# A change to a kernel

A Trainium2 kernel in raw Bass. Each change is traced through the code before it is run; then its result is given, and at the end why.

## The inputs

From the reference program:

~~~python
kernel_name = 'mk_vit_tower_d1_tok_img768_r4_30b605'
~~~

The reference program's inputs, by name, type and shape:

~~~text
x: float32 [64, 3, 128, 128]
L0_tok_Wq: float32 [64, 768, 192]
L0_tok_bq: float32 [64, 192]
L0_tok_Wk: float32 [64, 768, 192]
L0_tok_bk: float32 [64, 192]
L0_tok_Wv: float32 [64, 768, 192]
L0_tok_bv: float32 [64, 192]
L0_tok_ln_g: float32 [192]
L0_tok_ln_b: float32 [192]
L0_tok_p1_w: float32 [768, 192]
L0_tok_p1_b: float32 [192]
L0_tok_w0: float32 [192, 768]
L0_tok_b0: float32 [768]
L0_tok_w1: float32 [768, 768]
L0_tok_b1: float32 [768]
L0_tok_w2: float32 [768, 768]
L0_tok_b2: float32 [768]
L0_tok_w3: float32 [768, 768]
L0_tok_b3: float32 [768]
L0_tok_w4: float32 [768, 192]
L0_tok_b4: float32 [192]
L0_tok_p2_w: float32 [192, 192]
L0_tok_p2_b: float32 [192]
L0_attn_ln_in_g: float32 [192]
L0_attn_ln_in_b: float32 [192]
L0_attn_Wk: float32 [768, 192]
L0_attn_Wv: float32 [768, 192]
L0_attn_Wq: float32 [768, 192]
L0_attn_km_w1: float32 [48, 192]
L0_attn_km_b1: float32 [48]
L0_attn_km_w2: float32 [768, 48]
L0_attn_km_b2: float32 [768]
L0_attn_vm_w1: float32 [48, 192]
L0_attn_vm_b1: float32 [48]
L0_attn_vm_w2: float32 [768, 48]
L0_attn_vm_b2: float32 [768]
L0_attn_qm_w1: float32 [48, 192]
L0_attn_qm_b1: float32 [48]
L0_attn_qm_w2: float32 [768, 48]
L0_attn_qm_b2: float32 [768]
L0_attn_lnk_g: float32 [64]
L0_attn_lnk_b: float32 [64]
L0_attn_lnv_g: float32 [64]
L0_attn_lnv_b: float32 [64]
L0_attn_lnq_g: float32 [64]
L0_attn_lnq_b: float32 [64]
L0_attn_Wo: float32 [192, 768]
L0_attn_lr_scale: float32 [12]
L0_attn_Wg: float32 [192, 192]
L0_attn_bg: float32 [192]
L0_ffn_W1: float32 [128, 192]
L0_ffn_b1: float32 [128]
L0_ffn_W2: float32 [192, 128]
L0_ffn_b2: float32 [192]
L0_ffn_Wo: float32 [192, 192]
L0_ffn_bo: float32 [192]
L0_ffn_gamma: float32 [192]
L0_ffn_beta: float32 [192]
~~~

## The kernel

This version passes the check below. Parts that the changes do not touch are left out, as marked.

~~~python
import concourse.bass as bass
from concourse import mybir
from contextlib import ExitStack
F32 = mybir.dt.float32
F32R = mybir.dt.float32r
ALU = mybir.AluOpType
ACT = mybir.ActivationFunctionType
AX = mybir.AxisListType.X
P = 128
BATCH = 64
NPATCH = 64
INF = 768
CH = INF // P
ATT = 192
HALF = ATT // 2
HID = 768
HC = HID // P
PAIRS = NPATCH // 2
TILES = BATCH // 2
HEADS = 12
HD = 64
KD = HEADS * HD
ALL = 3 * KD
GROUPS = ALL // HD
MOD = ATT // 4
R2 = ATT - P
AUG = R2 + MOD + 1
INNER = 128
BLK = 16
NBLK = P // BLK
SEQ = 64
BPS = SEQ // BLK
HH = HEADS // 2
BLK_PITCH = BLK * SEQ + BLK
HEAD_PITCH = NBLK * BLK_PITCH
EPS = 1e-5
PIECE_BANK = (0, 1, 0, 7, 7, 7)
PIECES = [(0, 512, 0), (512, 256, 0), (768, 256, 1), (1024, 512, 1), (1536, 512, 2), (2048, 256, 2)]
SIGNALS = """
 first_in0 first_in1 first_in2 chain_in1 chain_in2 last_in par_in cw_in bt_mm bt_copied bt_ready eff_mm eff_ready ffn_mm ffn_cols ffn_ready lr_exp
 lr_ready ones_set cw_step cw_ready wx_in0 wx_in1
 bias_in0 bias_in1 h_out0 h_out1 qkv_done qk_mm v_mm qk_copied v_copied tqk_mm qkT_ready scores_mm rmax_ready
 nmax_ready expP_ready pt_mm pt_copied attn_mm attn_ready bstat_ready bvar_ready bvareps_ready brstd_ready bhat_ready
 att_ready attT_mm attT_copied proj_mm zmax_ready zneg_ready zexp_ready zrec_ready h_ready
 att_bias_ready powers_set probs_zero prec_ready region_ready fold_ready fold_mm
 hp_in0 hp_in1 cstat_ready cvar_ready c1 c2 c3 c4 c5 crstd_ready x_ready xh_ready xT_mm xlin_copied xgate_copied
# ... lines 47 to 55 left out
    def __init__(self, it, u, off=0):
        self.n = it * 2 + (u - off)
        self.half = it + (u - off) // 2
        self.par = (u - off) % 2
        self.known = isinstance(it, int)
    def inside(self, count):
        return not self.known or 0 <= self.n < count
    def after(self, back):
        return not self.known or self.n >= back
def pipeline(engine, count, depth, step):
    lead = depth
    for s in range(2 * lead):
        step(s // 2, s % 2)
    with engine.Fori(lead, count // 2) as it:
        step(it, 0)
        step(it, 1)
    for s in range(count, count + depth):
        step(s // 2, s % 2)
def build(nc, d, out):
    with ExitStack() as ctx:
        def sb(name, shape, dt=F32):
            return ctx.enter_context(nc.sbuf_tensor(name, shape, dt))
        S = {n: ctx.enter_context(nc.semaphore(n)) for n in SIGNALS}
        PS = ctx.enter_context(nc.psum_tensor("PS", [P, 8, 512], F32))
        n_dram = nc.dram_tensor("n_scratch", (HEADS * HEAD_PITCH,), F32, kind="Internal").ap()
        i_dram = nc.dram_tensor("i_scratch", (HEADS, NBLK, BLK, BLK), F32, kind="Internal").ap()
        h_dram = nc.dram_tensor("h_scratch", (BATCH, NPATCH, ATT), F32, kind="Internal").ap()
        cst = sb("cst", [P, 2 * P + 3 * SEQ + 2])
        ident = cst[:, 0:P]
        mask_n, mask_a, mask_e = [cst[:, P + i * SEQ:P + (i + 1) * SEQ] for i in range(3)]
        head_ones = cst[:, P + 3 * SEQ:P + 3 * SEQ + 2]
        same_head = cst[:, P + 3 * SEQ + 2:2 * P + 3 * SEQ + 2]
        vecs = sb("vecs", [P, 16])
        lnv_g, lnv_b, half_g, shift = [vecs[:, i:i + 1] for i in range(11, 15)]
        lnin_g1, lnin_g2, lnin_b1, lnin_b2 = [vecs[:, i:i + 1] for i in range(4)]
        lnk_g, lnk_b, lnq_g, lnq_b = [vecs[:, i:i + 1] for i in range(4, 8)]
        ffn_b1 = vecs[:, 8:9]
        att_bias = sb("att_bias", [HALF, 4])
        mod_bias = sb("mod_bias", [P, 3])
        tok_g = sb("tok_g", [P, ATT])
        gamma = sb("gamma", [P, ATT])
        beta = sb("beta", [P, ATT])
        ffn_bias = sb("ffn_bias", [P, ATT])
        ffn_b2 = sb("ffn_b2", [HALF, 2])
        ffn_b2w = sb("ffn_b2w", [HALF, 2, P])
        ffn_mean = sb("ffn_mean", [P, 4])
        lrs = sb("lrs", [P, HEADS + HH])
        lr = sb("lr", [P, HEADS + HH])
        beta_h = sb("beta_h", [P, HEADS + HH])
        spread = sb("spread", [P, P])
        p1w = sb("p1w", [P, CH, ATT])
        weff1 = sb("weff1", [HALF, ATT])
        weff2 = sb("weff2", [HALF + 1, ATT])
        mod1a = sb("mod1a", [P, 3 * MOD])
        mod1b = sb("mod1b", [R2, 3 * MOD])
        gate_a = sb("gate_a", [P, ATT])
        gate_b = sb("gate_b", [R2 + 1, ATT])
        wo = sb("wo", [P, HEADS // 2, ATT])
        ffn1a = sb("ffn1a", [P, INNER])
        ffn1b = sb("ffn1b", [R2, INNER])
        ffn_w2 = sb("ffn_w2", [HALF, 2, INNER])
        ffn_wo = sb("ffn_wo", [HALF, 2, ATT])
        ffn2 = sb("ffn2", [INNER, ATT])
        cw_hi = sb("cw_hi", [P, 2, ALL], F32R)
# ... lines 120 to 183 left out
        x_aug = part("second", P, 4, P)
# ... lines 185 to 195 left out
        ksq = part("second", P, HH, P)
        norm = part("second", P, 6, HEADS)
# ... lines 198 to 224 left out
        block = ctx.enter_context(nc.Block())
        def settled(engine):
            engine.nop(nofuse=True)
        def need(engine, signal, count):
            if count > 0:
                engine.wait_ge(S[signal], count)
        def upto(n, per=1, part=None):
            return min(per * n + (per if part is None else part), per * TILES)
        def live(n):
            return 0 <= n < TILES
        @block.sync
        def _(sp):
            small = [(cst[:, :], d["consts"]), (vecs[:, 0:9], d["vecs"]), (vecs[0:R2, 9:11], d["vecs2"]),
                     (att_bias[:, :], d["att_bias"]), (mod_bias[R2:R2 + MOD, :], d["mod_bias"]),
                     (tok_g[:, :], d["tok_g"].to_broadcast([P, ATT])), (gamma[:, :], d["gamma"].to_broadcast([P, ATT])),
                     (beta[:, :], d["beta"].to_broadcast([P, ATT])), (ffn_bias[:, :], d["bo"].to_broadcast([P, ATT])),
                     (ffn_b2[:, :], d["ffn_b2"]), (vecs[:, 11:13], d["lnv"]), (lrs[:, HEADS:], d["lr_pairs"]),
                     (lrs[:, 0:HEADS], d["lr_scale"].to_broadcast([P, HEADS])),
                     (chain_b[:, :, :], d["chain_b"]), (p2a[:, :], d["p2"][0:HALF]), (p2b[:, :], d["p2"][HALF:ATT + 1]),
                     (b4r[HALF:HALF + 1, :], d["b4"]), (ffn_w2[:, :, :], d["ffn_w2"]), (ffn_wo[:, :, :], d["ffn_wo"]),
                     (p1w[:, :, :], d["p1_w"])]
            for g in range(3):
                pair = slice(2 * g, 2 * g + 2)
                sp.dma_start(bt[0][:, pair, :], d["w0T"][:, pair, :]).then_inc(S[f"first_in{g}"], 16)
                sp.dma_start(chain_w[0][:, pair, :], d["w1"][:, pair, :]).then_inc(S[f"first_in{g}"], 16)
# ... lines 250 to 252 left out
            def load_biases(t):
                if t.after(2):
                    sp.wait_ge(S["attn_ready"], t.n - 1)
                    settled(sp)
                sp.dma_start(qk_bias[t.par][:, :, :], d["bqk"][t.n]).then_inc(S[f"bias_in{t.par}"], 16)
                for e in range(2):
                    sp.dma_start(bv[t.par][e * 64:e * 64 + 64, :], d["bv"][t.n, e].to_broadcast([64, ATT]))\
                      .then_inc(S[f"bias_in{t.par}"], 16)
            def load_pair(t):
                for j, (name, used_by) in enumerate((("Wq", "qk_mm"), ("Wk", "qk_mm"), ("Wv", "v_mm"))):
                    if t.after(2) and j != 1:
                        sp.wait_ge(S[used_by], t.n - 1)
                        settled(sp)
                    sp.dma_start(wt[t.par][:, :, j, :, :], d[name].rearrange("m e p c a -> m p e c a")[t.n])\
                      .then_inc(S[f"wx_in{t.par}"], 16)
                if t.after(2):
                    sp.wait_ge(S["qkv_done"], t.n - 1)
                    settled(sp)
                sp.dma_start(xt[t.par][:, :, :], d["x"][t.n]).then_inc(S[f"wx_in{t.par}"], 16)
            def store_h(t):
                sp.wait_ge(S["h_ready"], t.n + 1)
                settled(sp)
                for e in range(2):
                    sp.dma_start(h_dram.rearrange("b (m e) f -> m e b f", e=2)[t.n, e], hb[t.par][e * 64:e * 64 + 64, :])\
                      .then_inc(S[f"h_out{t.par}"], 16)
# ... lines 278 to 291 left out
            def step_b(it, u):
                t = Step(it, u)
                if t.inside(PAIRS):
                    load_pair(t)
                t = Step(it, u, 1)
                if t.inside(PAIRS):
                    load_biases(t)
                c2 = Step(it, u, 4)
                if c2.after(0):
                    store_h(c2)
# ... lines 302 to 313 left out
            def load_h(dst, signal, n):
                sp.dma_start(dst[n % 2][:, :], h_tiles[n]).then_inc(S[f"{signal}{n % 2}"], 16)
            def store_result(m):
                sp.wait_ge(S["res_ready"], m + 1)
                settled(sp)
                sp.dma_start(out_tiles[m], res[m % 2][:, :]).then_inc(S[f"out{m % 2}"], 16)
            def scatter_inverse(k):
                sp.wait_ge(S["d_ready"], k + 1)
                need(sp, "scatter_done", k * NBLK * 16)
                settled(sp)
                sp.dma_start(i_dram.rearrange("h b c t -> (h b) c t"), inv[:, :, :]).then_inc(S["inv_stored"], 16)
                sp.wait_ge(S["inv_stored"], (k + 1) * 16)
                need(sp, "y_mm", k)
                settled(sp)
                for b in range(NBLK):
                    at = b % BPS * BLK
                    sp.dma_start(dT[b * BLK:b * BLK + BLK, :, at:at + BLK],
                                 i_dram[:, b].rearrange("h c t -> c h t")).then_inc(S["scatter_done"], 16)
            def gather_blocks(j):
                sp.wait_ge(S["n_ready"], 4 * j + 4)
                need(sp, "gather_done", 16 * j)
                settled(sp)
                for e in range(2):
                    rows = bass.AP(n_dram.tensor, e * BPS * BLK_PITCH, [[SEQ, SEQ], [HEAD_PITCH, HEADS], [1, SEQ]])
                    sp.dma_start(rows, nmat[j % 2][64 * e:64 * e + 64, :, :]).then_inc(S["n_stored"], 16)
                sp.wait_ge(S["n_stored"], (j + 1) * 32)
                need(sp, "d_ready", j)
                settled(sp)
                diagonal = bass.AP(n_dram.tensor, 0, [[BLK_PITCH, NBLK * HEADS], [SEQ, BLK], [1, BLK]])
                sp.dma_start(blocks[:, :, :], diagonal).then_inc(S["gather_done"], 16)
# ... lines 344 to 364 left out
        def _(pe):
            def mm(dst, lhsT, rhs, first=True, last=True):
                return nc.tensor.matmul(dst, lhsT, rhs, start=first, stop=last)
            def chain_out(i):
                return PS[:, i // 2, (i % 2) * (ATT + 1):(i % 2 + 1) * (ATT + 1)]
# ... lines 370 to 401 left out
            def step_b(it, u):
                t, a, c2 = Step(it, u), Step(it, u, 1), Step(it, u, 2)
                new, mid, old = t.inside(PAIRS), a.inside(PAIRS), c2.inside(PAIRS)
                def qk_chunk(c_):
                    for e in range(2):
                        last = mm(PS[64 * e:64 * e + 64, 0, 0:2 * ATT], xt[t.par][:, c_, 64 * e:64 * e + 64],
                                  wt[t.par][:, e, 0:2, c_, :], c_ == 0, c_ == CH - 1)
                    if c_ == CH - 1:
                        last.then_inc(S["qk_mm"], 1)
                def v_chunk(c_):
                    for e in range(2):
                        last = mm(PS[64 * e:64 * e + 64, 1 + t.par, 0:ATT], xt[t.par][:, c_, 64 * e:64 * e + 64],
                                  wt[t.par][:, e, 2, c_, :], c_ == 0, c_ == CH - 1)
                    if c_ == CH - 1:
                        last.then_inc(S["v_mm"], 1)
                def p1_chunk(c_):
                    last = mm(PS[:, 1 + t.par, ATT:2 * ATT], xt[t.par][:, c_, :], p1w[:, c_, :], c_ == 0, c_ == CH - 1)
                    if c_ == CH - 1:
                        last.then_inc(S["qkv_done"], 1)
# ... lines 421 to 445 left out
                if old:
# ... lines 447 to 449 left out
                    nc.tensor.transpose(PS[0:HALF, 7, 0:P], att[:, 0:HALF], ident)
                    nc.tensor.transpose(PS[0:HALF, 7, P:2 * P], att[:, HALF:ATT], ident).then_inc(S["attT_mm"], 1)
                if new:
                    if t.after(2):
# ... lines 454 to 457 left out
                if old:
                    pe.wait_ge(S["attT_copied"], 2 * c2.n + 2)
                    mm(PS[:, 7, 2 * P:2 * P + ATT], attT1[:, :], weff1[:, :], True, False)
                    mm(PS[:, 7, 2 * P:2 * P + ATT], attT2[:, :], weff2[:, :], False, True).then_inc(S["proj_mm"], 1)
                if new:
                    for c_ in range(3, CH):
# ... lines 464 to 466 left out
                if mid:
                    pe.wait_ge(S["expP_ready"], 2 * a.n + 2)
                    if a.after(1):
                        pe.wait_ge(S["pt_copied"], a.n)
                    nc.tensor.transpose(PS[:, 5, 0:P], probs[:, :], ident).then_inc(S["pt_mm"], 1)
                if new:
                    for c_ in range(3, CH):
                        p1_chunk(c_)
                if mid:
                    pe.wait_ge(S["pt_copied"], a.n + 1)
                    pe.wait_ge(S["v_copied"], a.n + 1)
                    if a.after(1):
                        pe.wait_ge(S["attn_ready"], a.n)
                    mm(PS[:, 6, 0:ATT], probsT[:, :], v[a.par][:, :]).then_inc(S["attn_mm"], 1)
            for s in range(2):
                step_b(s // 2, s % 2)
# ... lines 483 to 489 left out
            pe.wait_ge(S["attn_ready"], PAIRS)
            def spread_shift():
                pe.wait_ge(S["fold_ready"], 3)
                pe.wait_ge(S["cw_in"], 160)
                for i in range(HH):
                    last = mm(PS[:, (2, 3, 5)[i // 2], i % 2 * ATT:(i % 2 + 1) * ATT], spread[:, :], wo[:, i, :])
                last.then_inc(S["fold_mm"], 1)
            def turn_x(x, j):
                pe.wait_ge(S["xh_ready"], x + 1)
                need(pe, "norm_copied", upto(j))
                need(pe, "mod_ready", 3 * x)
                for k, src in enumerate((xh, xn)):
                    nc.tensor.transpose(PS[:, 6, 2 * k * P:2 * k * P + P], src[:, 0:P], ident)
                    last = nc.tensor.transpose(PS[0:R2, 6, 2 * k * P + P:2 * k * P + 2 * P], src[:, P:ATT], ident)
                last.then_inc(S["xT_mm"], 1)
            def modifier(x):
                pe.wait_ge(S["xlin_copied"], 2 * x + 2)
                pe.wait_ge(S["xgate_copied"], 2 * x + 2)
                for part, (w, rows) in enumerate(((mod1a, P), (mod1b, R2))):
                    for m in range(3):
                        last = nc.tensor.matmul(PS[R2:R2 + MOD, 6, m * P:(m + 1) * P], w[:, m * MOD:(m + 1) * MOD],
                                                x_aug[0:rows, part, :], start=part == 0 and m == 0, stop=part == 1,
                                                skip_group_check=True)
                last.then_inc(S["mod_mm"], 1)
            def gates(x):
                pe.wait_ge(S["xgate_copied"], 2 * x + 2)
                need(pe, "at_ready", upto(x - 2, 4))
                need(pe, "n_ready", upto(x - 2, 4))
                mm(PS[:, 4, 0:ATT], xg1[:, :], gate_a[:, :], True, False)
                mm(PS[:, 4, 0:ATT], xg2[:, :], gate_b[:, :], False, True).then_inc(S["gate_mm"], 1)
            def project(t, pieces):
                for i in pieces:
# ... lines 522 to 541 left out
            def turn_kq(j):
# ... lines 543 to 549 left out
                need(pe, "f1_ready", upto(j - 3))
                need(pe, "gate_ready", upto(j + 1))
                for m, i, bank, at in [(0, i, 2, i) for i in range(4)] + [(1, i, 4, i) for i in range(4)]\
                        + [(0, 4, 3, 0), (0, 5, 3, 1), (1, 4, 3, 2), (1, 5, 3, 3)]:
                    last = nc.tensor.transpose(PS[:, bank, at * P:(at + 1) * P], kq[:, m * KD + i * P:m * KD + (i + 1) * P], ident)
                    if at == 3:
                        last.then_inc(S["kqT_mm"], 1)
            def key_norms(j):
                pe.wait_ge(S["ksq_ready"], j + 1)
                need(pe, "mod_ready", upto(j + 1, 3))
                for i in range(HH):
                    last = mm(PS[:, 6, 2 * i:2 * i + 2], ksq[:, i, :], head_ones)
                last.then_inc(S["norm_mm"], 1)
            def grams(j, half):
                if half == 0:
                    pe.wait_ge(S["kqT_ready"], 4 * j + 4)
                    need(pe, "outT_ready", upto(j - 2, 2))
                settled(pe)
                for i in (range(4), range(4, 6))[half]:
                    for odd, e, first, count in ((0, 0, 0, 2), (1, 1, 0, 1), (0, 1, 0, 2), (1, 0, 0, 1), (1, 1, 1, 1), (1, 0, 1, 1)):
                        rows = slice(64 * odd, 64 * odd + 64)
                        cols = slice(64 * e, 64 * e + 64)
                        to = 64 * (1 - e if first else e)
                        at = i % 4 * P + first * SEQ
                        last = mm(PS[to:to + 64, 2 + 2 * odd + half, at:at + count * SEQ], kqT[rows, i, 0, cols],
                                  kqT[rows, i, first:first + count, cols])
                last.then_inc(S["ga_mm"], 1)
            def across(dst, lhsT, rhs, stop):
                settled(pe)
                for h in range(HEADS):
                    for e in range(2):
                        rows = slice(64 * e, 64 * e + 64)
                        to = 64 * (1 - e if h % 2 else e)
                        done = nc.tensor.matmul(dst(slice(to, to + 64), h), lhsT[rows, h, :], rhs(rows, h),
                                                start=h < 2, stop=stop, skip_group_check=True)
                return done
            def along(odd, dst, rhs, start, stop):
                settled(pe)
                for h in range(odd, HEADS, 2):
                    for r in range(2):
                        rows = slice(64 * r, 64 * r + 64)
                        done = nc.tensor.matmul(dst(rows, h), eT[rows, h, :], rhs(rows, h),
                                                start=start and h == odd, stop=stop, skip_group_check=True)
                return done
            def by_parity(banks):
                return lambda rows, h: PS[rows, banks[h % 2], h // 2 * HD:(h // 2 + 1) * HD]
            in_f, in_a, in_z = by_parity((0, 1)), by_parity((0, 1)), by_parity((5, 2))
            def cols_of(src):
                return lambda rows, h: src[rows, h * HD:(h + 1) * HD]
            def form_e(k):
                pe.wait_ge(S["scatter_done"], (k + 1) * NBLK * 16)
                pe.wait_ge(S["n_ready"], 4 * k + 4)
                need(pe, "raw_ready", upto(k + 2, 6, 3))
                need(pe, "outT_ready", upto(k - 1, 2))
                across(in_f, nmat[k % 2], lambda rows, h: dT[rows, h, :], True).then_inc(S["f_mm"], 1)
            def start_y(k):
                pe.wait_ge(S["rscale_ready"], k + 1)
                pe.wait_ge(S["et_ready"], 2 * k + 2)
                across(in_a, dT, cols_of(rhs[k % 2]), False).then_inc(S["y_mm"], 1)
            def first_order(k, i):
                pe.wait_ge(S["y_ready"], 2 * k + i + 1)
                along(i, in_a, cols_of(y), False, False).then_inc(S["a1_mm"], 1)
            def second_order(k, i):
                pe.wait_ge(S["c1_ready"], 2 * k + i + 1)
                if i == 0:
                    need(pe, "at_ready", upto(k + 1, 4))
                    need(pe, "n_ready", upto(k + 1, 4))
                along(i, in_z, cols_of(c1), True, True).then_inc(S["z_mm"], 1)
            def third_order(k, i):
                pe.wait_ge(S["z_ready"], 2 * k + i + 1)
                along(i, in_a, cols_of(z), False, True).then_inc(S["a2_mm"], 1)
            def read_out(k):
                pe.wait_ge(S["c_ready"], 2 * k + 2)
                settled(pe)
                for h in range(HEADS):
                    odd = h % 2
                    for e in range(2):
                        r = 1 - e if odd else e
                        rows = slice(64 * r, 64 * r + 64)
                        dst = PS[64 * odd:64 * odd + 64, (1, 5)[e], h // 2 * SEQ:(h // 2 + 1) * SEQ]
                        last = mm(dst, c[rows, h * HD:(h + 1) * HD], amat[k % 2][rows, h, :])
                last.then_inc(S["out_mm"], 1)
            def weigh_out(l):
                pe.wait_ge(S["outT_ready"], 2 * l + 2)
                need(pe, "raw_ready", upto(l + 2, 6))
                need(pe, "f2_ready", l)
                for i in range(HH):
                    last = mm(PS[:, 7, 0:ATT], outT[:, i, :], wo[:, i, :], i == 0, i == HH - 1)
                last.then_inc(S["wo_mm"], 1)
            def turn_y2(l):
                pe.wait_ge(S["y2_ready"], l + 1)
                need(pe, "at_ready", upto(l + 2, 4))
                need(pe, "n_ready", upto(l + 2, 4))
                nc.tensor.transpose(PS[:, 3, 0:P], y2[:, 0:P], ident)
                nc.tensor.transpose(PS[0:R2, 3, P:2 * P], y2[:, P:ATT], ident).then_inc(S["y2T_mm"], 1)
            def ffn_first(l):
                pe.wait_ge(S["y2T_ready"], 2 * l + 2)
                mm(PS[:, 3, 2 * P:3 * P], ffn1a[:, :], y2T1[:, :], True, False)
                mm(PS[:, 3, 2 * P:3 * P], ffn1b[:, :], y2T2[:, :], False, True).then_inc(S["f1_mm"], 1)
            def ffn_second(l):
                pe.wait_ge(S["f1_ready"], l + 1)
                need(pe, "raw_ready", upto(l + 3, 6))
                mm(PS[:, 7, 0:ATT], f1[:, :], ffn2[:, :]).then_inc(S["f2_mm"], 1)
            for s in range(TILES + 5):
                x, t, j, k, l, m = s, s - 1, s - 2, s - 3, s - 4, s - 5
# ... lines 655 to 702 left out
        def _(act):
# ... lines 704 to 706 left out
            def step_b(it, u):
# ... lines 708 to 722 left out
                if a.inside(PAIRS):
# ... lines 724 to 729 left out
                    for e in range(2):
                        rows = slice(64 * e, 64 * e + 64)
                        act.activation(probs[rows, rows], PS[rows, 4, 0:64], ACT.Exp, bias=nmax[rows, :], scale=scale,
                                       accum_out=prob_sum[rows, :]).then_inc(S["expP_ready"], 1)
                if c2.inside(PAIRS):
                    act.wait_ge(S["zneg_ready"], c2.n + 1)
# ... lines 736 to 751 left out
            def turned_out(l):
                act.wait_ge(S["out_mm"], l + 1)
                need(act, "wo_mm", l)
                for e in range(2):
                    act.activation(outT[:, :, e * SEQ:(e + 1) * SEQ],
                                   PS[:, (1, 5)[e], 0:HH * SEQ].rearrange("p (a b) -> p a b", a=HH), ACT.Copy)\
                       .then_inc(S["outT_ready"], 1)
            def affine_kq(j):
                need(act, "ga_mm", 2 * j)
                need(act, "ksq_ready", j)
                for i, (m, pairs, bank, at) in enumerate(((0, slice(0, 4), 2, 0), (1, slice(0, 4), 4, 0),
                                                          (0, slice(4, 6), 3, 0), (1, slice(4, 6), 3, 2 * P))):
                    n = pairs.stop - pairs.start
                    act.wait_ge(S["kqT_mm"], 3 * j + min(i + 1, 3))
                    act.activation(kqT[:, pairs, m, :], PS[:, bank, at:at + n * P].rearrange("p (a b) -> p a b", a=n), ACT.Identity,
                                   scale=(lnk_g, lnq_g)[m], bias=(lnk_b, lnq_b)[m]).then_inc(S["kqT_ready"], 1)
            def key_squares(j):
                act.wait_ge(S["kqT_ready"], 4 * j + 4)
                need(act, "norm_mm", j)
                act.activation(ksq[:, :, :], kqT[:, :, 0, :], ACT.Square).then_inc(S["ksq_ready"], 1)
            def take_piece(t, i):
                col, width, m = PIECES[i]
                act.wait_ge(S["piece_mm"], 6 * t + i + 1)
                if i == 0:
                    need(act, "kq_ready", 2 * t)
                    need(act, "sq_ready", 3 * t)
                if i == 4:
                    need(act, "vs_ready", t)
                act.activation(raw[:, col:col + width], PS[:, PIECE_BANK[i], 0:width], ACT.Copy).then_inc(S["raw_ready"], 1)
            def squares(t, m):
                act.wait_ge(S["raw_ready"], 6 * t + 2 * m + 2)
                need(act, "ssq_ready", 3 * (t - 1) + m + 1)
                act.activation(sq[:, m * KD:(m + 1) * KD], raw[:, m * KD:(m + 1) * KD], ACT.Square, scale=HD ** -0.5).then_inc(S["sq_ready"], 1)
            def copy_x(x):
                act.wait_ge(S["xT_mm"], x + 1)
                need(act, "xr_ready", x)
                need(act, "gate_mm", x)
                act.activation(x_aug[:, 0, :], PS[:, 6, 0:P], ACT.Identity, scale=lnin_g1, bias=lnin_b1).then_inc(S["xlin_copied"], 1)
                act.activation(x_aug[0:R2, 1:4, :], PS[0:R2, 6, P:2 * P].unsqueeze(1).to_broadcast([R2, 3, P]), ACT.Identity,
                               scale=vecs[0:R2, 9:10], bias=vecs[0:R2, 10:11]).then_inc(S["xlin_copied"], 1)
                act.activation(xg1[:, :], PS[:, 6, 2 * P:3 * P], ACT.Copy).then_inc(S["xgate_copied"], 1)
                act.activation(xg2[0:R2, :], PS[0:R2, 6, 3 * P:4 * P], ACT.Copy).then_inc(S["xgate_copied"], 1)
            def gelu(x):
                act.wait_ge(S["mod_mm"], x + 1)
                rows = slice(R2, R2 + MOD)
                for m in range(3):
                    act.activation(x_aug[rows, 1 + m, :], PS[rows, 6, m * P:(m + 1) * P], ACT.Gelu,
                                   bias=mod_bias[rows, m:m + 1]).then_inc(S["mod_ready"], 1)
            def odd_heads(buf, i):
                return buf.rearrange("p (g o d) -> p g o d", o=2, d=HD)[:, :, i, :]
            def in_bank(bank):
                return PS[:, bank, 0:HH * HD].rearrange("p (g d) -> p g d", d=HD)
            def take_y(k, i):
                act.wait_ge(S["y_mm"], k + 1)
                need(act, "a1_mm", 2 * k)
                act.activation(odd_heads(y, i), in_bank((0, 1)[i]), ACT.Copy).then_inc(S["y_ready"], 1)
            def take_c1(k, i):
                act.wait_ge(S["a1_mm"], 2 * k + i + 1)
                need(act, "z_mm", 2 * k)
                act.activation(odd_heads(c1, i), in_bank((0, 1)[i]), ACT.Copy).then_inc(S["c1_ready"], 1)
            def take_z(k, i):
                act.wait_ge(S["z_mm"], 2 * k + i + 1)
                need(act, "a2_mm", 2 * k)
                act.activation(odd_heads(z, i), in_bank((5, 2)[i]), ACT.Copy).then_inc(S["z_ready"], 1)
            def take_c(k, i):
                act.wait_ge(S["a2_mm"], 2 * k + i + 1)
                need(act, "out_mm", k)
                act.activation(odd_heads(c, i), in_bank((0, 1)[i]), ACT.Copy).then_inc(S["c_ready"], 1)
            def copy_y2(l):
                act.wait_ge(S["y2T_mm"], l + 1)
                need(act, "f1_mm", l)
                act.activation(y2T1[:, :], PS[:, 3, 0:P], ACT.Copy).then_inc(S["y2T_ready"], 1)
                act.activation(y2T2[:, :], PS[0:R2, 3, P:2 * P], ACT.Copy).then_inc(S["y2T_ready"], 1)
            def relu(l):
                act.wait_ge(S["f1_mm"], l + 1)
                need(act, "f2_mm", l)
                act.activation(f1[:, :], PS[:, 3, 2 * P:3 * P], ACT.Relu, bias=ffn_b1).then_inc(S["f1_ready"], 1)
            def high_part(x):
                act.wait_ge(S["mod_ready"], 3 * x + 3)
                act.wait_ge(S["xlin_copied"], 2 * x + 2)
                need(act, "piece_mm", 6 * (x - 1))
                need(act, "xr_ready", x - 1)
                act.activation(xr_hi[x % 2][:, :, :], x_aug[:, :, :], ACT.Copy).then_inc(S["xr_hi"], 1)
            def scale_v(j):
                act.wait_ge(S["rs_ready"], 3 * j + 3)
                act.wait_ge(S["raw_ready"], 6 * j + 6)
                need(act, "rscale_ready", j - 1)
                for h in range(HEADS):
                    last = act.activation(vs[j % 2][:, h * HD:(h + 1) * HD], raw[:, 2 * KD + h * HD:2 * KD + (h + 1) * HD], ACT.Copy,
                                          scale=rs[:, 2 * HEADS + h:2 * HEADS + h + 1])
                last.then_inc(S["vs_ready"], 1)
            def open_gate(x):
                act.wait_ge(S["gate_mm"], x + 1)
                need(act, "gated_ready", x - 3)
                act.activation(gate[x % 4][:, :], PS[:, 4, 0:ATT], ACT.Tanh, scale=0.5).then_inc(S["gate_ready"], 1)
            def mean_square(l):
                act.wait_ge(S["f2_ready"], l + 1)
                need(act, "f_eps", l)
                act.activation(fsq[:, :], f2[:, :], ACT.Square, scale=float(ATT) ** -0.5, accum_out=tr[:, 2:3])\
                   .then_inc(S["fsq_ready"], 1)
# ... lines 852 to 900 left out
        def _(pool):
# ... lines 902 to 909 left out
            def step_b(it, u):
                c2 = Step(it, u, 2)
                if c2.inside(PAIRS):
                    pool.wait_ge(S["bvar_ready"], c2.n + 1)
                    pool.tensor_tensor(bvare[:, :], bvar[:, 1:2], eps[:, 0:1], ALU.add).then_inc(S["bvareps_ready"], 1)
                    pool.wait_ge(S["bvareps_ready"], c2.n + 1)
                    pool.tensor_tensor(brstd[:, :], bvare[:, :], root[:, 0:1], ALU.pow).then_inc(S["brstd_ready"], 1)
# ... lines 917 to 939 left out
            def output_rstd(m):
                pool.wait_ge(S["fsq_ready"], m + 1)
                pool.tensor_tensor(tr[:, 3:4], tr[:, 2:3], eps[:, 0:1], ALU.add).then_inc(S["f_eps"], 1)
                pool.wait_ge(S["f_eps"], m + 1)
                need(pool, "fg_ready", m)
                pool.tensor_tensor(tr[:, 4:5], tr[:, 3:4], root[:, 0:1], ALU.pow).then_inc(S["f_rstd"], 1)
            def residual_rstd(l):
                pool.wait_ge(S["tvar_ready"], l + 1)
                pool.tensor_tensor(tr[:, 0:1], tvar[:, 1:2], eps[:, 0:1], ALU.add).then_inc(S["t_eps"], 1)
                pool.wait_ge(S["t_eps"], l + 1)
                need(pool, "y2_ready", l)
                pool.tensor_tensor(tr[:, 1:2], tr[:, 0:1], root[:, 0:1], ALU.pow).then_inc(S["t_rstd"], 1)
            def shifted_residual(l):
                pool.wait_ge(S["h2_ready"], l + 1)
                need(pool, "res_ready", l)
                pool.tensor_tensor(h2b[:, :], h2[:, :], beta[:, :], ALU.add).then_inc(S["h2b_ready"], 1)
            def key_lengths(j):
                pool.wait_ge(S["norm_copied"], j + 1)
                need(pool, "n2", j)
                pool.tensor_tensor(norm[:, 1, :], norm[:, 0, :], square_root[:, 0:HEADS], ALU.pow).then_inc(S["n1"], 1)
            def scaled_mask(j):
                pool.wait_ge(S["rn_ready"], j + 1)
                need(pool, "n_ready", 4 * j)
                pool.tensor_tensor(nscale[:, :, :], mask_n.unsqueeze(1).to_broadcast([P, HEADS, SEQ]),
                                   norm[:, 5, :].unsqueeze(2).to_broadcast([P, HEADS, SEQ]), ALU.mult).then_inc(S["ns_ready"], 1)
            def head_rstds(t, m):
                cols = slice(m * HEADS, (m + 1) * HEADS)
                pool.wait_ge(S["ssq_ready"], 3 * t + m + 1)
                pool.tensor_tensor(rs_var[:, cols], ssq[:, cols], eps[:, cols], ALU.add).then_inc(S["rs_var"], 1)
                pool.wait_ge(S["rs_var"], 3 * t + m + 1)
                if m < 2:
                    need(pool, "kq_ready", 2 * (t - 1) + m + 1)
                else:
                    need(pool, "vs_ready", t)
                pool.tensor_tensor(rs[:, cols], rs_var[:, cols], root[:, cols], ALU.pow).then_inc(S["rs_ready"], 1)
            for s in range(-1, TILES + 5):
                x, t, j, l, m = s, s - 1, s - 2, s - 4, s - 5
# ... lines 977 to 993 left out
        def _(dve):
# ... lines 995 to 1006 left out
            dve.tensor_scalar(spread[:, :], same_head, shift, 0.5 / HD, ALU.mult, ALU.mult).then_inc(S["fold_ready"], 1)
            dve.tensor_tensor(att_bias[:, 0:2], att_bias[:, 0:2], att_bias[:, 2:4], ALU.add).then_inc(S["att_bias_ready"], 1)
            dve.tensor_copy(ffn_b2w[:, :, :], ffn_b2[:, :].unsqueeze(2).to_broadcast([HALF, 2, P])).then_inc(S["ffn_cols"], 1)
            for k in range(3):
# ... lines 1011 to 1034 left out
            def centre_weights(k):
                parts = (P, AUG)[k]
                group = cw[0:parts, k, :].rearrange("p (g d) -> p g d", d=HD)
                if k == 0:
                    dve.wait_ge(S["cw_in"], 160)
                    dve.tensor_scalar(cw[R2:AUG, 1, :], cw[R2:AUG, 1, :], 0.1, None, ALU.mult).then_inc(S["cw_step"], 1)
                    dve.wait_ge(S["cw_step"], 1)
                dve.tensor_reduce(cw_sum[0:parts, k, :], group, AX, ALU.add).then_inc(S["cw_step"], 1)
# ... lines 1043 to 1047 left out
            def split_weights(k):
                parts = (P, AUG)[k]
                dve.wait_ge(S["cw_step"], 4 * k + 4)
                dve.tensor_copy(cw_hi[0:parts, k, :], cw[0:parts, k, :]).then_inc(S["cw_step"], 1)
                dve.wait_ge(S["cw_step"], 4 * k + 5)
                dve.tensor_tensor(cw_lo[0:parts, k, :], cw[0:parts, k, :], cw_hi[0:parts, k, :].bitcast(F32), ALU.subtract)\
                   .then_inc(S["cw_ready"], 1)
# ... lines 1055 to 1112 left out
            def step_b_and_weights(it, u):
                step_b(it, u)
                s = Step(it, u)
                if s.known and 2 <= s.n < 6:
                    (centre_weights, split_weights)[s.n % 2]((s.n - 2) // 2)
            pipeline(dve, PAIRS, 4, step_b_and_weights)
            dve.wait_ge(S["region_ready"], 5)
            def fold_weights():
                dve.wait_ge(S["fold_mm"], 1)
                for i in range(3):
                    pair = wo[:, 2 * i:2 * i + 2, :]
                    dve.scalar_tensor_tensor(out=pair, in0=pair, scalar=half_g, in1=PS[:, (2, 3, 5)[i], 0:2 * ATT]
                                             .rearrange("p (a b) -> p a b", a=2), op0=ALU.mult, op1=ALU.add)\
                       .then_inc(S["fold_ready"], 1)
                dve.wait_ge(S["fold_ready"], 6)
                dve.tensor_tensor(wo[:, :, :], wo[:, :, :], lr[:, HEADS:].unsqueeze(2).to_broadcast([P, HH, ATT]), ALU.mult)\
                   .then_inc(S["fold_ready"], 1)
            def diag(buf, at, *dims):
                return bass.AP(buf.tensor, buf.offset + at, [buf.ap[0]] + [list(n) for n in dims])
            def invert_small(k):
                dve.wait_ge(S["gather_done"], (k + 1) * 16)
                need(dve, "inv_stored", k * 16)
                for r in range(1, 4):
                    if r > 1:
                        dve.wait_ge(S["sub_step"], 6 * k + r - 1)
                    step = BLK * 4 + 4
                    dve.tensor_tensor(diag(prod, 0, (r * r, 4), (r, r), (1, r)), diag(inv, 0, (step, 4), (BLK, r), (1, r)),
                                      diag(blocks, r * BLK, (step, 4), (0, r), (1, r)), ALU.mult).then_inc(S["sub_mul"], 1)
                    dve.wait_ge(S["sub_mul"], 7 * k + r)
                    dve.tensor_reduce(diag(inv, r, (step, 4), (BLK, r)), diag(prod, 0, (r * r, 4), (r, r), (1, r)), AX, ALU.add)\
                       .then_inc(S["sub_step"], 1)
# ... lines 1144 to 1169 left out
            def invert(k):
                invert_small(k)
                join(k, 4, 3).then_inc(S["sub_step"], 1)
                join(k, 8, 5).then_inc(S["d_ready"], 1)
            def moments(t, m):
                dve.wait_ge(S["sq_ready"], 3 * t + m + 1)
                need(dve, "rs_var", 3 * (t - 1) + m + 1)
                dve.tensor_reduce(ssq[:, m * HEADS:(m + 1) * HEADS], sq.rearrange("p (g d) -> p g d", d=HD)
                                  [:, m * HEADS:(m + 1) * HEADS, :], AX, ALU.add).then_inc(S["ssq_ready"], 1)
            def scale(t, m):
                dve.wait_ge(S["rs_ready"], 3 * t + m + 1)
                need(dve, "kqT_mm", 3 * t)
                dve.tensor_tensor(kq[:, m * KD:(m + 1) * KD].rearrange("p (g d) -> p g d", d=HD),
                                  raw[:, m * KD:(m + 1) * KD].rearrange("p (g d) -> p g d", d=HD),
                                  rs[:, m * HEADS:(m + 1) * HEADS].unsqueeze(2).to_broadcast([P, HEADS, HD]), ALU.mult)\
                   .then_inc(S["kq_ready"], 1)
            def take_e(k, i):
                dve.wait_ge(S["f_mm"], k + 1)
                need(dve, "a2_mm", 2 * k)
                dve.tensor_tensor(eT[:, i:HEADS:2, :], PS[:, i, 0:HH * SEQ].rearrange("p (h t) -> p h t", h=HH),
                                  mask_e.unsqueeze(1).to_broadcast([P, HH, SEQ]), ALU.mult).then_inc(S["et_ready"], 1)
            def gate_and_add(l):
                dve.wait_ge(S["wo_mm"], l + 1)
# ... lines 1193 to 1205 left out
            def norm_h2(l):
                dve.wait_ge(S["t_rstd"], l + 1)
                dve.wait_ge(S["tvar_ready"], l + 1)
                need(dve, "y2T_mm", l)
                dve.tensor_scalar(y2[:, :], h2[:, :], tvar[:, 0:1], tr[:, 1:2], ALU.subtract, ALU.mult).then_inc(S["y2_ready"], 1)
            def gram_half(odd, half, m):
                n = (4, 2)[half]
                return PS[:, 2 + 2 * odd + half, 0:n * P].rearrange("p (i m t) -> p i m t", i=n, m=2)[:, :, m, :]
            def heads_of(odd, half):
                return slice(8 * half + odd, 8 * half + odd + (7, 3)[half], 2)
            def take_a(j, half):
                dve.wait_ge(S["ga_mm"], 2 * j + half + 1)
                need(dve, "out_mm", j - 1)
                for odd in range(2):
                    dve.tensor_tensor(amat[j % 2][:, heads_of(odd, half), :], gram_half(odd, half, 1),
                                      mask_a.unsqueeze(1).to_broadcast([P, (4, 2)[half], SEQ]), ALU.mult).then_inc(S["at_ready"], 1)
            def take_n(j, half):
                dve.wait_ge(S["ns_ready"], j + 1)
                need(dve, "n_stored", 32 * (j - 1))
                need(dve, "f_mm", j - 1)
                for odd in range(2):
                    dve.tensor_tensor(nmat[j % 2][:, heads_of(odd, half), :], gram_half(odd, half, 0),
                                      nscale[:, heads_of(odd, half), :], ALU.mult).then_inc(S["n_ready"], 1)
            def take_norm(j):
                dve.wait_ge(S["norm_mm"], j + 1)
                need(dve, "n1", j)
                dve.tensor_copy(norm[:, 0, :], PS[:, 6, 0:HEADS]).then_inc(S["norm_copied"], 1)
            def inverse_norms(j):
                dve.wait_ge(S["n1"], j + 1)
                need(dve, "ns_ready", j)
                dve.tensor_scalar(norm[:, 2, :], norm[:, 1, :], 1e-6, None, ALU.add).then_inc(S["n2"], 1)
                dve.wait_ge(S["n2"], j + 1)
                need(dve, "rscale_ready", j)
                dve.reciprocal(norm[:, 3, :], norm[:, 2, :]).then_inc(S["n3"], 1)
                dve.wait_ge(S["n3"], j + 1)
                dve.tensor_tensor(norm[:, 4, :], norm[:, 3, :], norm[:, 3, :], ALU.mult).then_inc(S["n4"], 1)
                dve.wait_ge(S["n4"], j + 1)
                dve.wait_ge(S["lr_ready"], 4)
                dve.tensor_tensor(norm[:, 5, :], norm[:, 4, :], beta_h[:, 0:HEADS], ALU.mult).then_inc(S["rn_ready"], 1)
            def right_side(j):
                dve.wait_ge(S["vs_ready"], j + 1)
                dve.wait_ge(S["n3"], j + 1)
                need(dve, "y_mm", j - 1)
                dve.scalar_tensor_tensor(out=rhs[j % 2].rearrange("p (g d) -> p g d", d=HD),
                                         in0=vs[j % 2].rearrange("p (g d) -> p g d", d=HD), scalar=1.0,
                                         in1=norm[:, 3, :].unsqueeze(2).to_broadcast([P, HEADS, HD]),
                                         op0=ALU.add, op1=ALU.mult).then_inc(S["rscale_ready"], 1)
            def moments_h(x):
                dve.wait_ge(S[f"hp_in{x % 2}"], (x // 2 + 1) * 16)
                dve.bn_stats(cstat[:, :], hp[x % 2][:, :]).then_inc(S["cstat_ready"], 1)
                dve.wait_ge(S["cstat_ready"], x + 1)
                need(dve, "c4", x)
                settled(dve)
                dve.bn_aggr(cvar[:, :], cstat[:, :]).then_inc(S["cvar_ready"], 1)
            def normalise(x):
                dve.wait_ge(S["cvar_ready"], x + 1)
                dve.wait_ge(S["c2"], x + 1)
                need(dve, "xT_mm", x)
                dve.tensor_scalar(xn[:, :], hp[x % 2][:, :], cvar[:, 0:1], rstd_parts[:, 1:2], ALU.subtract, ALU.mult)\
                   .then_inc(S["x_ready"], 1)
                dve.wait_ge(S["x_ready"], x + 1)
                dve.wait_ge(S["crstd_ready"], x + 1)
                dve.tensor_scalar(xh[:, :], xn[:, :], rstd_parts[:, 5:6], None, ALU.mult).then_inc(S["xh_ready"], 1)
            def low_part(x):
                dve.wait_ge(S["xr_hi"], x + 1)
                need(dve, "piece_mm", 6 * (x - 1))
                dve.tensor_tensor(xr_lo[x % 2][:, :, :], x_aug[:, :, :], xr_hi[x % 2][:, :, :].bitcast(F32), ALU.subtract).then_inc(S["xr_ready"], 1)
            def ffn_out(l):
                dve.wait_ge(S["f2_mm"], l + 1)
                need(dve, "fsq_ready", l)
                need(dve, "fg_ready", l)
                dve.tensor_tensor(f2[:, :], PS[:, 7, 0:ATT], ffn_bias[:, :], ALU.add).then_inc(S["f2_ready"], 1)
            def result(m):
                dve.wait_ge(S["f2_ready"], m + 1)
                dve.wait_ge(S["f_rstd"], m + 1)
                dve.scalar_tensor_tensor(out=fg[:, :], in0=f2[:, :], scalar=tr[:, 4:5], in1=gamma[:, :], op0=ALU.mult, op1=ALU.mult)\
                   .then_inc(S["fg_ready"], 1)
                dve.wait_ge(S["fg_ready"], m + 1)
                dve.wait_ge(S["h2b_ready"], m + 1)
                if m >= 2:
                    dve.wait_ge(S[f"out{m % 2}"], m // 2 * 16)
                dve.tensor_tensor(res[m % 2][:, :], fg[:, :], h2b[:, :], ALU.add).then_inc(S["res_ready"], 1)
# ... lines 1288 to 1329 left out
def host_layout(i):
# ... lines 1331 to 1346 left out
    d["chain_b"] = np.stack([a["tok_" + b].reshape(HC, P).T for b in ("b1", "b2", "b3")], axis=1)
    d["p2"] = np.concatenate([a["tok_p2_w"], row(a["tok_p2_b"])])
    d["b4"] = row(a["tok_b4"])
    d["att_bias"] = np.concatenate([a["tok_ln_b"].reshape(2, HALF).T, a["tok_p1_b"].reshape(2, HALF).T], axis=1)
    d["tok_g"] = row(a["tok_ln_g"])
    twice = lambda b: np.concatenate([b, b])
    d["vecs"] = np.stack([a["attn_ln_in_g"][0:P], a["attn_ln_in_g"][0:P], a["attn_ln_in_b"][0:P], a["attn_ln_in_b"][0:P],
                          twice(a["attn_lnk_g"]), twice(a["attn_lnk_b"]), twice(a["attn_lnq_g"]), twice(a["attn_lnq_b"]),
                          a["ffn_b1"]], axis=1)
    d["vecs2"] = np.stack([a["attn_ln_in_g"][P:], a["attn_ln_in_b"][P:]], axis=1)
    d["mod_bias"] = np.stack([a[f"attn_{m}m_b1"] for m in "kqv"], axis=1)
    d["mod1T"] = np.concatenate([a[f"attn_{m}m_w1"].T for m in "kqv"], axis=1)
    d["modT"] = np.concatenate([np.concatenate([a[f"attn_{m}m_w2"].T, row(a[f"attn_{m}m_b2"])]) for m in "kqv"], axis=1)
    d["kqvT"] = np.concatenate([a["attn_Wk"].T, a["attn_Wq"].T, a["attn_Wv"].T], axis=1)
    d["gateT"] = np.concatenate([a["attn_Wg"].T, row(a["attn_bg"])])
    d["WoT"] = a["attn_Wo"].T.reshape(HEADS // 2, P, ATT).transpose(1, 0, 2)
    d["lnv"] = np.stack([twice(a["attn_lnv_g"]), twice(a["attn_lnv_b"])], axis=1)
    d["lr_scale"] = row(a["attn_lr_scale"])
    d["lr_pairs"] = np.repeat(a["attn_lr_scale"].reshape(HH, 2).T, HD, axis=0)
    d["ffn1T"] = a["ffn_W1"].T
    d["ffn_w2"] = a["ffn_W2"].reshape(2, HALF, INNER).transpose(1, 0, 2)
# ... lines 1368 to 1379 left out
def kernel(**inputs):
    import numpy as np
    import concourse.bacc as bacc
    from concourse.bass_utils import run_bass_kernel_spmd as run
    nc = bacc.Bacc("TRN2", target_bir_lowering=False, num_devices=1)
    arrays = {"in_" + k: v for k, v in host_layout(inputs).items()}
    d = {k[3:]: nc.dram_tensor(k, v.shape, mybir.dt.from_np(v.dtype), kind="ExternalInput").ap() for k, v in arrays.items()}
    out = nc.dram_tensor("out", (BATCH, NPATCH, ATT), F32, kind="ExternalOutput").ap()
    build(nc, d, out)
    return run(nc, [arrays], core_ids=[0]).results[0]["out"]
~~~

## The check

Each version is built for the chip and then run in the instruction-level simulator with its race detector on. The run must end, and the outputs must be finite and agree with the reference within bounds. A version can fail by a data race, a semaphore race, a deadlock, NaN or inf, wrong values, a read of memory that it has not written, or a refusal by the build. The simulator fills memory that was never written with NaN and refuses most reads of bytes that still belong to an earlier tile.

## Change 1, to the kernel above

~~~diff
--- before.py
+++ after.py
@@ -34,6 +34,8 @@
 BLK_PITCH = BLK * SEQ + BLK
 HEAD_PITCH = NBLK * BLK_PITCH
 EPS = 1e-5
+NORM_AT = 500
+MOD_PAIR = R2 + MOD
 PIECE_BANK = (0, 1, 0, 7, 7, 7)
 PIECES = [(0, 512, 0), (512, 256, 0), (768, 256, 1), (1024, 512, 1), (1536, 512, 2), (2048, 256, 2)]
 SIGNALS = """
@@ -91,7 +93,7 @@
         lnk_g, lnk_b, lnq_g, lnq_b = [vecs[:, i:i + 1] for i in range(4, 8)]
         ffn_b1 = vecs[:, 8:9]
         att_bias = sb("att_bias", [HALF, 4])
-        mod_bias = sb("mod_bias", [P, 3])
+        mod_bias = sb("mod_bias", [P, 2])
         tok_g = sb("tok_g", [P, ATT])
         gamma = sb("gamma", [P, ATT])
         beta = sb("beta", [P, ATT])
@@ -106,8 +108,8 @@
         p1w = sb("p1w", [P, CH, ATT])
         weff1 = sb("weff1", [HALF, ATT])
         weff2 = sb("weff2", [HALF + 1, ATT])
-        mod1a = sb("mod1a", [P, 3 * MOD])
-        mod1b = sb("mod1b", [R2, 3 * MOD])
+        mod1a = sb("mod1a", [P, MOD_PAIR + MOD])
+        mod1b = sb("mod1b", [R2, MOD_PAIR + MOD])
         gate_a = sb("gate_a", [P, ATT])
         gate_b = sb("gate_b", [R2 + 1, ATT])
         wo = sb("wo", [P, HEADS // 2, ATT])
@@ -235,7 +237,7 @@
         @block.sync
         def _(sp):
             small = [(cst[:, :], d["consts"]), (vecs[:, 0:9], d["vecs"]), (vecs[0:R2, 9:11], d["vecs2"]),
-                     (att_bias[:, :], d["att_bias"]), (mod_bias[R2:R2 + MOD, :], d["mod_bias"]),
+                     (att_bias[:, :], d["att_bias"]), (mod_bias[0:MOD_PAIR, :], d["mod_bias"]),
                      (tok_g[:, :], d["tok_g"].to_broadcast([P, ATT])), (gamma[:, :], d["gamma"].to_broadcast([P, ATT])),
                      (beta[:, :], d["beta"].to_broadcast([P, ATT])), (ffn_bias[:, :], d["bo"].to_broadcast([P, ATT])),
                      (ffn_b2[:, :], d["ffn_b2"]), (vecs[:, 11:13], d["lnv"]), (lrs[:, HEADS:], d["lr_pairs"]),
@@ -496,7 +498,7 @@
                 last.then_inc(S["fold_mm"], 1)
             def turn_x(x, j):
                 pe.wait_ge(S["xh_ready"], x + 1)
-                need(pe, "norm_copied", upto(j))
+                need(pe, "norm_copied", upto(j, 2))
                 need(pe, "mod_ready", 3 * x)
                 for k, src in enumerate((xh, xn)):
                     nc.tensor.transpose(PS[:, 6, 2 * k * P:2 * k * P + P], src[:, 0:P], ident)
@@ -506,9 +508,9 @@
                 pe.wait_ge(S["xlin_copied"], 2 * x + 2)
                 pe.wait_ge(S["xgate_copied"], 2 * x + 2)
                 for part, (w, rows) in enumerate(((mod1a, P), (mod1b, R2))):
-                    for m in range(3):
-                        last = nc.tensor.matmul(PS[R2:R2 + MOD, 6, m * P:(m + 1) * P], w[:, m * MOD:(m + 1) * MOD],
-                                                x_aug[0:rows, part, :], start=part == 0 and m == 0, stop=part == 1,
+                    for i, (first, cols) in enumerate(((0, slice(0, MOD_PAIR)), (R2, slice(MOD_PAIR, MOD_PAIR + MOD)))):
+                        last = nc.tensor.matmul(PS[first:MOD_PAIR, 6, i * P:(i + 1) * P], w[:, cols],
+                                                x_aug[0:rows, part, :], start=part == 0 and i == 0, stop=part == 1,
                                                 skip_group_check=True)
                 last.then_inc(S["mod_mm"], 1)
             def gates(x):
@@ -557,8 +559,13 @@
             def key_norms(j):
                 pe.wait_ge(S["ksq_ready"], j + 1)
                 need(pe, "mod_ready", upto(j + 1, 3))
+                settled(pe)
                 for i in range(HH):
-                    last = mm(PS[:, 6, 2 * i:2 * i + 2], ksq[:, i, :], head_ones)
+                    for e in range(2):
+                        tokens = slice(64 * e, 64 * e + 64)
+                        for odd, bank in enumerate((6, 3)):
+                            rows = slice(64 * odd, 64 * odd + 64)
+                            last = mm(PS[tokens, bank, NORM_AT + i:NORM_AT + i + 1], ksq[rows, i, tokens], head_ones[rows, odd:odd + 1])
                 last.then_inc(S["norm_mm"], 1)
             def grams(j, half):
                 if half == 0:
@@ -794,9 +801,9 @@
             def gelu(x):
                 act.wait_ge(S["mod_mm"], x + 1)
                 rows = slice(R2, R2 + MOD)
-                for m in range(3):
-                    act.activation(x_aug[rows, 1 + m, :], PS[rows, 6, m * P:(m + 1) * P], ACT.Gelu,
-                                   bias=mod_bias[rows, m:m + 1]).then_inc(S["mod_ready"], 1)
+                for m, (at, i) in enumerate(((slice(0, MOD), 0), (rows, 0), (rows, 1))):
+                    act.activation(x_aug[rows, 1 + m, :], PS[at, 6, i * P:(i + 1) * P], ACT.Gelu,
+                                   bias=mod_bias[at, i:i + 1]).then_inc(S["mod_ready"], 1)
             def odd_heads(buf, i):
                 return buf.rearrange("p (g o d) -> p g o d", o=2, d=HD)[:, :, i, :]
             def in_bank(bank):
@@ -954,7 +961,7 @@
                 need(pool, "res_ready", l)
                 pool.tensor_tensor(h2b[:, :], h2[:, :], beta[:, :], ALU.add).then_inc(S["h2b_ready"], 1)
             def key_lengths(j):
-                pool.wait_ge(S["norm_copied"], j + 1)
+                pool.wait_ge(S["norm_copied"], 2 * j + 2)
                 need(pool, "n2", j)
                 pool.tensor_tensor(norm[:, 1, :], norm[:, 0, :], square_root[:, 0:HEADS], ALU.pow).then_inc(S["n1"], 1)
             def scaled_mask(j):
@@ -1229,7 +1236,8 @@
             def take_norm(j):
                 dve.wait_ge(S["norm_mm"], j + 1)
                 need(dve, "n1", j)
-                dve.tensor_copy(norm[:, 0, :], PS[:, 6, 0:HEADS]).then_inc(S["norm_copied"], 1)
+                for odd, bank in enumerate((6, 3)):
+                    dve.tensor_copy(norm[:, 0, odd:HEADS:2], PS[:, bank, NORM_AT:NORM_AT + HH]).then_inc(S["norm_copied"], 1)
             def inverse_norms(j):
                 dve.wait_ge(S["n1"], j + 1)
                 need(dve, "ns_ready", j)
@@ -1354,8 +1362,11 @@
                           twice(a["attn_lnk_g"]), twice(a["attn_lnk_b"]), twice(a["attn_lnq_g"]), twice(a["attn_lnq_b"]),
                           a["ffn_b1"]], axis=1)
     d["vecs2"] = np.stack([a["attn_ln_in_g"][P:], a["attn_ln_in_b"][P:]], axis=1)
-    d["mod_bias"] = np.stack([a[f"attn_{m}m_b1"] for m in "kqv"], axis=1)
-    d["mod1T"] = np.concatenate([a[f"attn_{m}m_w1"].T for m in "kqv"], axis=1)
+    gap = np.zeros(R2 - MOD, np.float32)
+    pairs = [np.concatenate([a["attn_km_b1"], gap, a["attn_qm_b1"]]), np.concatenate([np.zeros(R2, np.float32), a["attn_vm_b1"]])]
+    d["mod_bias"] = np.stack(pairs, axis=1)
+    k1, q1, v1 = [a[f"attn_{m}m_w1"].T for m in "kqv"]
+    d["mod1T"] = np.concatenate([k1, np.zeros((ATT, R2 - MOD), np.float32), q1, v1], axis=1)
     d["modT"] = np.concatenate([np.concatenate([a[f"attn_{m}m_w2"].T, row(a[f"attn_{m}m_b2"])]) for m in "kqv"], axis=1)
     d["kqvT"] = np.concatenate([a["attn_Wk"].T, a["attn_Wq"].T, a["attn_Wv"].T], axis=1)
     d["gateT"] = np.concatenate([a["attn_Wg"].T, row(a["attn_bg"])])
~~~

### Trace

1. The hunks in order.
 - Constants `NORM_AT = 500` and `MOD_PAIR = R2 + MOD`, which is 64 + 48 = 112.
 - `mod_bias` becomes `[P, 2]`; `mod1a` and `mod1b` widen from 144 to 160 columns.
 - The sync load fills `mod_bias[0:112, :]`.
 - `turn_x` waits for `norm_copied` at `upto(j, 2)`.
 - `modifier` issues two matmuls per part into bank 6: rows 0:112 in columns 0:128, rows 64:112 in columns 128:256.
 - `key_norms` gains `settled(pe)` and 24 matmuls of K=64, M=64, N=1: even heads to bank 6, odd heads to bank 3, columns 500:506.
 - `gelu` reads rows 0:48 for m=0 and 64:112 for m=1, 2.
 - `key_lengths` waits for `2 * j + 2`.
 - `take_norm` makes two copies, one per bank, with two increments.
 - The host lays out `mod_bias` and `mod1T` with a gap.

2. Do the widths agree? The host joins k1 (48), a gap (16), q1 (48) and v1 (48), 160 columns in all. `mod1a` has 112 + 48 = 160. Columns 0:112 put k on output rows 0:48, zeros on 48:64 and q on 64:112; columns 112:160 put v on rows 64:112. The bias columns are k, 16 zeros, q (112 rows) and 64 zeros, v (112 rows). The `mod1T` load is in a left-out line, but the shapes on both sides match.

3. Does accumulation in `modifier` survive the single start flag? Part 0, i=0 starts and covers rows 0:112, hence all four quadrants of bank 6. Part 0, i=1 has no start and meets cleared bits in columns 128:256, so it overwrites. Part 1 adds to both. The Trainium skill's PSUM page gives the zero region as the bank times the written quadrants, which covers rows 64:112 for i=1. This closes.

4. Does `gelu` put the right data in place? m=0 reads PSUM rows 0:48 with `mod_bias[0:48, 0:1]` and writes `x_aug` rows 64:112, an equal count at a different start. m=1 reads rows 64:112, block 0; m=2 reads block 1. All bytes were written by the two matmul groups. Starts 0 and 64 are quadrant starts; the Trainium skill does not forbid a shift between ScalarE input and output. `mod_ready` still rises by 3.

5. Do the `norm_copied` counts agree? `take_norm(0)` raises it to 2, and `key_lengths(0)` waits for 2. For j=15 the wait is 32; for j=31 it is 64, with `upto(31, 2)` = min(64, 64). `turn_x` with j=-1 gets 0, skipped by `need`. The counts close.

6. Are the norms right? `head_ones[rows, odd:odd+1]` on rows 64*odd sums one head over 64 partitions. Column 500+i holds head 2i in bank 6 and head 2i+1 in bank 3. `norm[:, 0, odd:HEADS:2]` interleaves them again as 2i+odd. Both token halves are written for all six columns, so no unwritten byte is read. 500+6 = 506 stays below 512.

7. Do different row tiles meet in one bank inside `key_norms`? Bank 6 receives only rows 0:64 and bank 3 only rows 64:128, so within this function they do not.

8. Bank 6 against its neighbours: `key_norms(j)` waits for `mod_ready` at `upto(j + 1, 3)`; for j=0 that is 6, so x=0 and x=1 have been read by `gelu`. The ScalarE reads of columns 384:512 come before that on the same data chain. The next `turn_x` waits for both norm copies. Bank 6 closes.

9. Bank 3 is new for the norms. Its other users are `turn_kq` (columns 0:512), `grams(j, 1)` with odd=0 (`2 + 2 * odd + half` = 3, columns 0:256), `turn_y2` and `ffn_first` (0:384). `turn_kq(j)` is read by `affine_kq`, which ends with `kqT_ready` at 4j+4; `key_squares` waits for that, and `key_norms` for `ksq_ready`. Those ScalarE reads are ordered before the new write. `turn_y2(l)` waits for `n_ready` of j=l+2, which descends from `ns_ready` and the norm copies. That side closes too.

10. What orders `grams(j, 1)` and its readers against the norms in bank 3? The step loop is left out, so both placements must be tried.
 - `key_norms(j)` issued before `grams(j, 1)`: `take_norm(j)` reads bank 3 on VectorE after `norm_mm`. `grams` waits, at half 0 only, for `kqT_ready` 4j+4 and `outT_ready`; at half 1 only `settled(pe)` stands. Neither signal follows `norm_copied`. TensorE can write bank 3 while VectorE copies from it.
 - `key_norms(j)` issued after `grams(j, 1)`: `take_a(j, 1)` reads bank 3 on VectorE after `ga_mm` 2j+2. `key_norms` waits for `ksq_ready` and `mod_ready`, both ScalarE signals that do not follow `at_ready`. TensorE writes columns 500:506 while VectorE may still read columns 0:256.

11. Do the disjoint columns save this? The choice of column 500 keeps the norms clear of the grams' 0:256 in bytes. The PSUM page of the Trainium skill says that two engines on one bank and quadrant collide even at disjoint columns. Both sides span all four quadrants: `to` takes 0 and 64 in the grams, and the norm copy reads all 128 partitions. For j=0 the window already exists; for j=15 the same waits stand with larger numbers. The old code kept the norms in bank 6, where `turn_x` guarded their copy. A wait in the left-out step loop could close the pair, but no printed line does.

12. Do later byte overlaps add anything? `turn_kq(j + 1)` rewrites columns 384:512 of bank 3; an earlier `turn_x` wait on `norm_copied`, or `turn_y2` through `n_ready`, would order that, as far as the hidden order allows. This is a lesser doubt.

13. Weighing: the modifier packing, counts, shapes and values close. The open place is bank 3, where either placement leaves one TensorE write and one VectorE read unordered. The forecast is a PSUM bank conflict, reported as a data race, between the norms and the half-1 grams. The doubt is the unseen step loop, and whether disjoint columns are reported.

Verdict before the run: it fails with a data race (chance of passing: 39 in 100).

### Result

The version failed with a data race.

~~~text
PsumBankConflict: PSUM bank conflict (core 0): PE WRITE(PS) and the earlier DVE READ(PS) both use PSUM bank 3, partitions 0-31, and nothing orders them: the earlier instruction is DVE instruction #511 and engine PE is only synchronized with DVE instructions through #506.
Prior Instruction I-18158 : DVE TensorCopy out=[dt.float32@region_set+12797:[[31600, 128], [2, 6]]] in=[dt.float32@PS_set+2036:[[4096, 128], [1, 6]]]  update:S[norm_copied]++1
Current Instruction I-1878 :  PE Matmult out=[dt.float32@PS_set+1536:[[4096, 64], [1, 128]]] in=[dt.float32@region_set+11516:[[31600, 64], [128, 2], [1, 64]], dt.float32@region_set+11516:[[31600, 64], [1, 64]]] start_tensor_calc=True stop_tensor_calc=True tile_size=(64, 64) tile_position=(0, 0) 
~~~

## Trying a fix

Step 10's first placement holds: DVE #511 reads PS+2036, bank 3 column 500, in `take_norm`; I-1878 writes PS+1536 from `grams(j, 1)`. PE has synchronized with DVE only through #506. Half 1 must wait for both copies, the nearest point that keeps the packing.

~~~diff
--- before.py
+++ after.py
@@ -572,4 +572,6 @@
                     pe.wait_ge(S["kqT_ready"], 4 * j + 4)
                     need(pe, "outT_ready", upto(j - 2, 2))
+                else:
+                    pe.wait_ge(S["norm_copied"], 2 * j + 2)
                 settled(pe)
                 for i in (range(4), range(4, 6))[half]:
~~~

The count 2j+2 covers both norm copies, so the half-1 grams can no longer enter bank 3 during the read, and `turn_kq(j + 1)` inherits that order. The report shows the copy recorded before the write, so `take_norm` likely precedes `take_a(j, 1)` on VectorE. The new risk is a deadlock in a later step, should the left-out VectorE order place the copy behind work that needs later TensorE output. Passing is more likely. Chance of passing: 80 in 100.

The patched version passed the check.

The run confirms that the wait on `norm_copied` closes the reported pair without a deadlock in the order of the left-out loops; the patched version was not run on a chip. The patch cures the fault. Count 2j+2 is needed, since the bank 3 copy is the second of each `take_norm`. It gives up the overlap of the half-1 grams with the copies and keeps all of the packing.

## Why change 1 failed

The rule is that of the Trainium skill's PSUM page: two engines must be kept apart by bank and quadrant, not by address, so columns 500:506 and 0:128 of one bank still conflict. In the kernel before the change the norms lay in bank 6, where the wait of `turn_x` on `norm_copied` guarded their copy; bank 3 had no such wait before `grams(j, 1)`.

On a chip an actual overlap would raise a collision error and can corrupt the read, says that page; whether it overlaps was not run.

The trace in hindsight. The forecast was right. Step 10 decided it, with step 11 ruling out the disjoint columns; the first placement, norms before `grams(j, 1)`, is the one met, which settles the order that the left-out step loop hid. Step 9 is false where it says "Its other users are" and lists four: `spread_shift` also writes bank 3, through `(2, 3, 5)[i // 2]`, columns 0:384. That does not alter the finding. Step 10's second placement was not met. The doubt whether disjoint columns are reported is settled: they are. As for step 12, the patched version leaves the norms in bank 3 and passed, so the check found no unordered rewrite by `turn_kq(j + 1)` there.

To carry over. When a small PSUM result moves to columns left free in a shared bank, look at every other access to the same bank and quadrants from a different engine than the new write or the new read. Something must order each such pair, whichever of the two comes first; disjoint columns do not excuse a missing order.
